# A change to a kernel

A Trainium2 kernel in raw Bass. Each change is traced through the code before it is run; then its result is given, and at the end why.

## The inputs

From the reference program:

~~~python
kernel_name = 'mk_audio_tower_d1_tok_audfeat256_r4_81ca60'
~~~

The reference program's inputs, by name, type and shape:

~~~text
x: float32 [16, 750, 64]
L0_tok_W_in: float32 [2, 64, 64]
L0_tok_b_in: float32 [2, 64]
L0_tok_W_out: float32 [2, 64, 64]
L0_tok_b_out: float32 [2, 64]
L0_tok_core_diag: float32 [64]
L0_tok_conv_filter: float32 [15]
L0_attn_ln_g: float32 [64]
L0_attn_ln_b: float32 [64]
L0_attn_fwd_w_ih: float32 [192, 64]
L0_attn_fwd_w_hh: float32 [192, 64]
L0_attn_fwd_b_ih: float32 [192]
L0_attn_fwd_b_hh: float32 [192]
L0_attn_rev_w_ih: float32 [192, 64]
L0_attn_rev_w_hh: float32 [192, 64]
L0_attn_rev_b_ih: float32 [192]
L0_attn_rev_b_hh: float32 [192]
L0_attn_gate_w: float32 [64, 128]
L0_attn_gate_b: float32 [64]
L0_attn_out_w: float32 [64, 64]
L0_attn_out_b: float32 [64]
L0_ffn_Wq_pk: float32 [64, 512]
L0_ffn_pk_keys: float32 [2, 64, 8, 32]
L0_ffn_Wq: float32 [64, 512]
L0_ffn_keys_table: float32 [32768, 64]
L0_ffn_values_table: float32 [32768, 64]
L0_ffn_Wo: float32 [512, 64]
~~~

## The kernel

This version passes the check below. Parts that the changes do not touch are left out, as marked.

~~~python
from contextlib import ExitStack
import numpy as np
import concourse.bass as bass
from concourse import mybir
ALU = mybir.AluOpType
ACT = mybir.ActivationFunctionType
AX_X = mybir.AxisListType.X
F32 = mybir.dt.float32
U32 = mybir.dt.uint32
B, T_IN, D = 16, 750, 64
TAPS, STRIDE = 15, 2
T = (T_IN - 1) // STRIDE + 1
PAD = TAPS // 2
PAIRS = B // 2
H, K, NK = 8, 16, 64
TT = 125
NT = T // TT
BLK = T_IN // TT
EPS = 1e-5
LOWEST = -3.0e38
HIGHEST = 3.0e38
HK = H * K
SEGMENTS = []
for _a in range(K):
    _nb = K // (_a + 1)
    if SEGMENTS and SEGMENTS[-1][2] == _nb:
        SEGMENTS[-1][1] += 1
    else:
        SEGMENTS.append([_a, 1, _nb])
CAND = sum(na * nb for _, na, nb in SEGMENTS)
PAIR_ROWS = (TT + 1) // 2
GROUP = 7
NG = -(-PAIR_ROWS // GROUP)
GROUPS = [range(g * GROUP, min((g + 1) * GROUP, PAIR_ROWS)) for g in range(NG)]
GH = 4
DH = H - GH
CHUNKS = NK * NK // 128
HALF = CHUNKS // 2
# ... lines 39 to 44 stand in the diff
    ("ident", 128), ("mean", 128), ("vecs", 4 + 3 + TAPS + 3), ("gate_lo", 128), ("gate_hi", 128),
    ("diff_lo", 128), ("diff_hi", 128), ("pick_lo", 128), ("pick_hi", 128), ("outw", 128),
    ("mask8", 8), ("iota", CAND), ("causal", T + TT), ("headoff", GH), ("wq", 512), ("wo", 512),
]
EARLY = [
    ("conv", 4 * TT), ("ones", TT), ("lastbias", 3 * 128),
    ("win0", 128), ("win1", 128), ("wout1", 128), ("wout0", 128), ("wih", 192), ("whh", 192),
    ("bih", 192), ("bhh", 192), ("dirsel", 2 * B), ("wqpkT", 256), ("keys", 1024),
]
HALVES = [("pick", CHUNKS * 128), ("moves", 16 * 128), ("drop", 2 * 128), ("iota_keys", NK * K), ("ident", 128), ("rank", K)]
WIDTH = sum(w for _, w in FIELDS)
EARLY_WIDTH = sum(w for _, w in EARLY)
HALVES_WIDTH = sum(w for _, w in HALVES)
V_BTOK, V_CORE, V_LNG, V_LNB, V_FILT = 0, 4, 5, 6, 7
V_GATEB = V_FILT + TAPS
V_OUTB = V_GATEB + 1
V_EPS = V_OUTB + 1
def fields(tensor, names):
    views, at = {}, 0
    for name, width in names:
        views[name] = tensor[:, at:at + width]
        at += width
    return views
def build(nc, x, pack, early, halves, table, dense, minus, out):
    hu = nc.dram_tensor("rows_in", (2, B, D, T), F32).ap()
    with ExitStack() as ctx:
        cst = ctx.enter_context(nc.sbuf_tensor("cst", [128, WIDTH], F32))
        keymat = ctx.enter_context(nc.sbuf_tensor("keymat", [68, 1024], F32))
        ps = ctx.enter_context(nc.psum_tensor("ps", [128, 8, 512], F32))
        col = fields(cst, FIELDS)
        with ExitStack() as until_mix:
            hist = until_mix.enter_context(nc.sbuf_tensor("hist", [128, T, B], F32))
            resall = until_mix.enter_context(nc.sbuf_tensor("resall", [128, PAIRS, T], F32))
            with ExitStack() as until_gru:
                def sb(name, shape):
                    return until_gru.enter_context(nc.sbuf_tensor(name, shape, F32))
                first = sb("early", [128, EARLY_WIDTH])
                core = sb("core", [128, 1])
                steps = sb("steps", [128, T, 2 * B])
                both = {**col, **fields(first, EARLY)}
                token_mixer(nc, x, (pack, early), (cst, first), both, core, steps, resall, ps)
                states = sb("states", [64, T, 2 * B])
                gru(nc, both, steps, states, ps)
                turn_and_fold(nc, both, states, hist, keymat, ps)
            mix(nc, col, hist, resall, hu, ps)
        attention(nc, col, keymat, halves, table, dense, minus, hu, out, ps)
def token_mixer(nc, x, packs, csts, col, core, steps, resall, ps):
    vec = col["vecs"]
    with ExitStack() as ctx:
        def sb(name, shape):
            return [ctx.enter_context(nc.sbuf_tensor(f"{name}{u}", shape, F32)) for u in range(2)]
        def sem(name):
            return [ctx.enter_context(nc.semaphore(f"a_{name}{u}")) for u in range(2)]
        xin = sb("xin", [TT, BLK, 2, 64])
        xT = sb("xT", [128, T_IN])
        one = sb("layer_a", [128, T_IN])
        two = sb("layer_b", [128, T_IN])
        hin = sb("conv_in", [TT, BLK, 128])
        cen = sb("cen", [TT, 6, 64])
        sq = sb("sq", [TT, 6, 64])
        nrm = sb("nrm", [TT, 6, 64])
        twice = sb("twice_normed", [TT, 6, 64])
        res = sb("res", [TT, 6, 64])
        mean = sb("sum", [TT, 6])
        sd = sb("sd", [TT, 6])
        s_cst, s_setup = (ctx.enter_context(nc.semaphore(n)) for n in ("a_consts_loaded", "a_setup_done"))
        s_x, s_tr, s_xT = sem("x_loaded"), sem("x_transposed"), sem("xT_copied")
        s_l, s_th, s_sq, s_l3 = sem("layer_product"), sem("tanh_done"), sem("squared_by_core"), sem("last_layer_product")
        s_cv, s_sum, s_cen, s_csq = sem("conv_product"), sem("summed"), sem("centred"), sem("centred_squared")
        s_var, s_sd, s_rec, s_nrm = sem("variance"), sem("deviation"), sem("deviation_inverted"), sem("normed")
        s_r, s_rt, s_re = sem("residual"), sem("residual_turned"), sem("residual_copied")
        s_n2, s_nt, s_pa, s_pd = sem("normed_twice"), sem("normed_turned"), sem("low_placed"), sem("high_placed")
        conv = col["conv"].rearrange("p (k q) -> p k q", k=4)
        block = ctx.enter_context(nc.Block())
        @block.sync
        def _(sp):
            for dst, src in zip(csts, packs):
                sp.dma_start(dst[:], src[:]).then_inc(s_cst, 16)
            with sp.Fori(0, PAIRS // 2) as g:
                for u in range(2):
# ... lines 125 to 188 left out
        def _(act):
            act.wait_ge(s_cst, 32)
            nc.scalar.activation(core[:], vec[:, V_CORE:V_CORE + 1], ACT.Abs).then_inc(s_setup, 1)
            with act.Fori(0, PAIRS // 2) as g:
                for k, dst in enumerate((one, two, two)):
# ... lines 194 to 273 left out
def gru(nc, col, steps, states, ps):
# ... lines 275 to 278 left out
    with ExitStack() as ctx:
        def sb(name, shape, dt=F32):
            return ctx.enter_context(nc.sbuf_tensor(name, shape, dt))
        def sem(name):
            return ctx.enter_context(nc.semaphore(name))
# ... lines 284 to 289 left out
        after = sb("n_h", [64, 2, 2 * N])
# ... lines 291 to 295 left out
        which = sb("which", [128, LEN, N], BF16)
        s_b, s_set = sem("g_bias_chain"), sem("g_places_zeroed")
        s_r, s_n, s_z = sem("g_r_product"), sem("g_n_product"), sem("g_z_product")
        s_rs, s_zs, s_ns = sem("g_r_sigmoid"), sem("g_z_sigmoid"), sem("g_n_tanh")
        s_pre, s_omz, s_zh = sem("g_n_before_tanh"), sem("g_one_minus_z"), sem("g_zh")
        s_h, s_st = sem("g_state_moving"), sem("g_state")
        s_kept, s_passed = sem("g_state_kept"), sem("g_passed")
# ... lines 303 to 437 left out
def mix(nc, col, hist, resall, hu, ps):
    vec = col["vecs"]
    with ExitStack() as ctx:
        def sb(name, shape):
            return ctx.enter_context(nc.sbuf_tensor(name, shape, F32))
        def sem(name):
            return ctx.enter_context(nc.semaphore(name))
# ... lines 445 to 451 left out
        s_gp, s_g, s_dp, s_m1, s_m2 = (sem(n) for n in ("m_gate_product", "m_gate", "m_diff_product", "m_gated", "m_mixed"))
        s_op, s_h, s_mp, s_c, s_q = (sem(n) for n in ("m_out_product", "m_h", "m_mean", "m_centred", "m_squared"))
        s_vp, s_sd, s_r, s_u = (sem(n) for n in ("m_variance", "m_deviation", "m_inverted", "m_u"))
        s_st = sem("m_stored")
# ... lines 456 to 467 left out
        def _(pe):
# ... lines 469 to 471 left out
            for i in range(PAIRS + 3):
                if i < PAIRS:
                    if i >= 2:
                        pe.wait_ge(s_g, i - 1)
# ... lines 476 to 499 left out
        def _(act):
            for i in range(PAIRS + 3):
                if i < PAIRS:
                    act.wait_ge(s_gp, i + 1)
                    nc.scalar.activation(gate[:, i, :], ps[:, i % 2, 0:T], ACT.Sigmoid,
                                         bias=vec[:, V_GATEB:V_GATEB + 1]).then_inc(s_g, 1)
# ... lines 506 to 519 left out
        def _(dve):
            for i in range(PAIRS + 3):
                if i < PAIRS:
                    dve.wait_ge(s_g, i + 1)
# ... lines 524 to 554 left out
ITEMS = [(h, c) for h in (7, 0, 1, 2, 3, 4, 5, 6) for c in range(NT)]
OLD = 5 * NT
# ... lines 557 to 559 left out
VALUE_AT = {h: SIM_AT[3 * k] + 1 for k, h in enumerate((7, 0, 1, 2, 3, 4, 5, 6))}
EAT_AT = [u * 56 // (NT * NG) for u in range(NT * NG)]
AHEAD = 4
PART_AT = {1: 3, 2: 19, 3: 35, 0: 48}
def places():
# ... lines 565 to 590 left out
    for c in range(NT):
        for name, cost in SLICES:
# ... lines 593 to 596 left out
            if name == "nwhere_c" and c + 1 < NT:
# ... lines 598 to 607 left out
    for u in range(NT * NG):
# ... lines 609 to 626 left out
def ordinals(units):
    tables = []
    for first in units:
        table = {}
        for kind in ("prologue", "first", "mid", "last", "epilogue"):
            keys = [key for key, at in sorted(first.items(), key=lambda x: x[1]) if present(key, kind)]
            table[kind] = {key: i + 1 for i, key in enumerate(keys)}
        tables.append(table)
    return tables
def attention(nc, cst, keymat, halves, table, dense, minus, hu, out, ps):
    ident = cst["ident"]
    dve_at, act_at, units = places()
    order = ordinals(units)
    size = [{kind: len(table[kind]) for kind in table} for table in order]
    assert max(dve_at.values()) < STEPS and max(max(first.values()) for first in units) < STEPS - 1
    assert all(units[1]["turn", c] >= max(at for first in units for (name, u), at in first.items() if name == "eat" and u // NG == c)
               for c in range(NT))
    query_order = {h: i for i, h in enumerate(sorted(range(0, H, 2), key=lambda h: units[0]["query", h]))}
    value_order = {h: i for i, h in enumerate(sorted(range(H), key=lambda h: units[0]["value", h]))}
    with ExitStack() as ctx:
        BF16 = mybir.dt.bfloat16
        def sb(name, shape, dt=F32):
            return ctx.enter_context(nc.sbuf_tensor(name, shape, dt))
        def sem(name):
            return ctx.enter_context(nc.semaphore(name))
        rows = sb("rows", [128, PAIR_ROWS, 2 * D])
        wmat = sb("wmat", [128, NT, PAIR_ROWS, 8])
        idxT = sb("idxT", [128, NT, PAIR_ROWS], U32)
        kvT = sb("kvT", [128, H, T])
        kvg = sb("kvg", [128, GH, T])
        vout = sb("vout", [TT, H, NT, D])
        kdup = sb("kdup", [68, DH, 2, NK])
        kpart = sb("kpart", [68, DH, 2, 4, NK // 2])
        parts = sb("parts", [128, 2, 2, T], BF16)
        left = sb("left", [128, 2, T])
        dtab = sb("dtab", [128, SLOTS, PIECE * 128])
        half = sb("half", [128, HALVES_WIDTH], BF16)
        ex = sb("ex", [128, 2, 2, T])
        w = sb("w", [128, 2, 2, T])
        u_front, u_dense = sb("u_front", [68, T]), sb("u_dense", [68, T])
        h_now = sb("h_now", [128, T])
        rank_front, rank_dense = sb("rank_front", [128, DH, T], BF16), sb("rank_dense", [128, DH, T], BF16)
        sc = sb("sc", [TT, 16, NK])
        top = sb("top", [TT, 16, K])
        topi = sb("topi", [TT, 16, K], U32)
        topf = sb("topf", [TT, 2, GH, K])
        topb = sb("topb", [TT, 2, DH, K], BF16)
        cs = sb("cs", [TT, H, CAND])
        ci = sb("ci", [TT, GH, CAND])
        fin = sb("fin", [TT, H, K])
        posi = sb("posi", [TT, GH, K], U32)
        posf = sb("posf", [TT, GH, K])
        hot = sb("hot", [TT, 2, K, CAND])
        idxf = sb("idxf", [TT, GH, K])
        idxd = sb("idxd", [TT, 2, GH, K])
        ew = sb("ew", [TT, H, K])
        ewd = sb("ewd", [TT, 2, GH, K])
        esum = sb("esum", [TT, H])
        einv = sb("einv", [TT, GH])
        lnz = sb("lnz", [TT, DH])
        mz = sb("mz", [TT, 68])
        sel = sb("sel", [TT, DH, CAND])
        more = sb("more", [TT, DH, 4])
        wgt = sb("wgt", [TT, DH, 2, K], BF16)
        eq = sb("eq", [TT, 2, NK, K], BF16)
        eq4 = sb("eq4", [TT, DH, 2, NK, 4], BF16)
        qt = sb("qt", [128, H, T])
        sm = sb("sm", [TT, 2, T])
        prob = sb("prob", [TT, 2, T])
        probT = sb("probT", [TT, 2, T])
        dg = sb("dg", [TT, 2, TT])
        mx = sb("mx", [TT, 3, len(ITEMS)])
        osb = sb("osb", [TT, NT, D])
        hv = fields(half, HALVES)
        pick = hv["pick"].rearrange("p (c k) -> p c k", c=CHUNKS)
        moves = hv["moves"].rearrange("p (r b k) -> p r b k", r=8, b=2)
        drop = hv["drop"].rearrange("p (b k) -> p b k", b=2)
        s_pt, s_hi, s_mid, s_lo = (sem(n) for n in ("d_part_product", "d_part_high", "d_part_middle", "d_part_low"))
        s_kdup, s_blank = sem("d_keys_placed"), sem("c_unused_rows_zeroed")
        s_half, s_passed = sem("c_halves_loaded"), sem("c_passed")
        s_row, s_h = sem("c_rows_loaded"), sem("c_residual_loaded")
        s_piece = [sem(f"c_piece_loaded{i}") for i in range(SLOTS)]
        s_cur = sem("c_row_promoted")
        s_X, s_D, s_ex, s_w, s_main, s_acc = (sem(n) for n in ("d_exponent", "d_rank_sum", "d_exp", "d_weight", "d_product", "d_head_copied"))
        s_empty = [sem("c_bank5_emptied"), sem("c_bank6_emptied")]
        s_fs, s_fs2, s_fk = sem("c_score_product"), sem("c_score_product2"), sem("c_scores_used")
        s_fd = sem("c_front_vector_chain")
        s_few, s_fexp, s_es, s_ln = sem("c_exponents_ready"), sem("c_exponentials"), sem("c_sums_ready"), sem("c_sums_logged")
# ... lines 715 to 720 stand in the diff
        s_o, s_osb, s_out = sem("c_out_summed"), sem("c_out_copied"), sem("c_out_stored")
        block = ctx.enter_context(nc.Block())
        def run(eng, front, promote, begin, step):
            for p in range(STEPS):
                front(p, "prologue", 0, 0)
            begin(0, "prologue")
            def batch(n, kind):
                for p in range(STEPS):
                    step(p, kind, n)
                    if p == 1:
                        promote(n, "prologue" if kind == "first" else "mid")
                    if kind != "last":
                        front(p, kind, n + 1, n * NT + NT)
            batch(0, "first")
            with eng.Fori(0, B - 2) as i:
                batch(i + 1, "mid")
            batch(B - 1, "last")
            for p in range(TURN_AT[OLD] + 1):
                step(p, "epilogue", B)
        def nothing(*_):
            pass
        def is_first(f, upto):
            return isinstance(f, int) and f < upto
        def emptied(which, kind, n, key, before=0):
            sz = size[which]
            after_first = sz["prologue"] + sz["first"]
            rank = order[which][kind][key] - before
            if kind == "prologue":
                return rank
            if kind == "first":
                return sz["prologue"] + rank
            if kind == "epilogue":
                return after_first + (B - 2) * sz["mid"] + sz["last"] + rank
            return n * sz["mid"] + (after_first - sz["mid"] + rank)
        def items(at, p, kind):
            return [m for m in range(len(ITEMS)) if at[m] == p and present(("sim", m), kind)]
        def count(n, m):
            return n * len(ITEMS) + (m - OLD)
        def here(which, p, kind):
            return [key for key, at in units[which].items() if at == p and present(key, kind)]
        def settle(eng):
            eng.sem_inc(s_passed, 1)
        @block.sync
        def _(sp):
            def row(b):
                sp.dma_start(u_front[0:64, :], hu[1, bass.ds(b, 1)].rearrange("o d t -> (o d) t")).then_inc(s_row, 16)
            def piece(i):
                h, part = i // 4, slice((i % 4) * PIECE * 128, (i % 4 + 1) * PIECE * 128)
                sp.dma_start(dtab[:, i % SLOTS, :], dense[h, :, part]).then_inc(s_piece[i % SLOTS], 16)
            def store(n):
                sp.wait_ge(s_osb, n)
                dst = out[bass.ds(n - 1, 1)].rearrange("o (c t) d -> t (o c) d", c=NT)
                sp.dma_start(dst, osb[:]).then_inc(s_out, 16)
            def batch(n, kind):
                sp.wait_ge(s_cur, n + 1)
                sp.dma_start(h_now[0:64], hu[0, bass.ds(n, 1)].rearrange("o d t -> (o d) t")).then_inc(s_h, 16)
                if kind != "last":
                    sp.wait_ge(s_X, n * STEPS + AHEAD)
                    row(n + 1)
                for i in range(4 * DH):
                    if i == 11 and kind != "first":
                        store(n)
                    if not (kind == "last" and i + SLOTS >= 4 * DH):
                        sp.wait_ge(s_main, n * STEPS + 4 * (i + 1))
                        piece((i + SLOTS) % (4 * DH))
            sp.dma_start(kdup[64:68], minus.rearrange("r h (j k) -> r h j k", j=2)).then_inc(s_kdup, 16)
            row(0)
            for i in range(SLOTS):
                piece(i)
            batch(0, "first")
            with sp.Fori(0, B - 2) as i:
                batch(i + 1, "mid")
            batch(B - 1, "last")
            store(B)
            sp.wait_ge(s_out, 16 * (B + 1))
        @block.gpsimd
        def _(pool):
            for blank in (u_front[64:68], keymat[64:68], kpart[64:68], h_now[64:128], qt[64:128]):
                nc.gpsimd.memset(blank, 0.0).then_inc(s_blank, 1)
            pool.dma_start(half[:], halves[:]).then_inc(s_half, 16)
            with pool.Fori(0, B) as n:
                for c in range(NT):
                    pool.wait_ge(s_fT, n * NT + (c + 1))
# ... lines 804 to 815 stand in the diff
            def mm(out_, lhsT, rhs, start=True, stop=True, open_bank=False):
                return nc.tensor.matmul(out_, lhsT, rhs, start=start, stop=stop, skip_group_check=open_bank)
            nc.tensor.nop().then_inc(s_rf, NG)
            pe.wait_ge(s_half, 16)
            pe.wait_ge(s_kdup, 16 + 4)
            pe.wait_ge(s_blank, 5)
            def free(which, kind, n, key):
                if not (kind == "prologue" and order[which][kind][key] == 1):
                    pe.wait_ge(s_empty[which], emptied(which, kind, n, key, before=1))
            def front(p, kind, b, f0):
                n = b - 1
                for which in range(2):
                    for key in here(which, p, kind):
                        name, c = key
                        f = f0 + c
                        if name == "score":
                            free(0, kind, n, key)
                            pe.wait_ge(s_row, b * 16 + 16)
                            mm(ps[0:TT, 5, :], u_front[:, c * TT:(c + 1) * TT], keymat[:, 0:512]).then_inc(s_fs, 1)
                        if name == "score2":
                            free(1, kind, n, key)
                            pe.wait_ge(s_row, b * 16 + 16)
                            mm(ps[0:TT, 6, :], u_front[:, c * TT:(c + 1) * TT], keymat[:, 512:1024]).then_inc(s_fs2, 1)
                        if name == "part" and c < 2:
                            part(c, kind, n)
                        if name == "rank":
                            free(1, kind, n, key)
                            pe.wait_ge(s_eq, f + 1)
                            for h in range(DH):
                                for a in range(4):
                                    last = mm(ps[:, 6, h * TT:(h + 1) * TT], eq4[:, h, :, :, a].rearrange("p s k -> p (s k)"),
                                              hv["ident"][0:TT, 0:TT], start=(a == 0), stop=(a == 3))
                            last.then_inc(s_rk, 1)
                        if name == "turn":
                            free(1, kind, n, key)
                            pe.wait_ge(s_fi, f + 1)
                            nc.tensor.transpose(ps[0:68, 6, 0:TT], mz[:], ident[0:TT, 0:TT])
                            nc.tensor.transpose(ps[:, 6, 128:128 + TT], idxd[:].rearrange("p s h k -> p (s h k)"), ident[0:TT, 0:TT])
                            nc.tensor.transpose(ps[:, 6, 256:256 + TT], ewd[:].rearrange("p s h k -> p (s h k)"),
                                                ident[0:TT, 0:TT]).then_inc(s_ft, 1)
            def exponent(n, p):
                h, half, r = p // HALF, p % HALF // 8, p % 8
                if r == 0:
                    pe.wait_ge(s_lo, n * (2 * DH) + (2 * h + half + 1))
                if p == AHEAD:
                    pe.wait_ge(s_cur, n + 1)
                if not (isinstance(n, int) and n == 0 and p == 0):
                    pe.wait_ge(s_ex, n * STEPS + p)
                u = u_front if p < AHEAD else u_dense
                for j in range(2):
                    if r == 0 and half == 1:
                        mm(ps[:, j, 0:T], drop[:, j, :], parts[:, h % 2, 0, :], start=False, stop=True, open_bank=True)
                    if r == 0 and half == 0:
                        mm(ps[:, j, 0:T], kdup[:, h].rearrange("p j k -> p (j k)"), u[:, :], start=True, stop=True, open_bank=True)
                    last = mm(ps[:, j, 0:T], moves[:, r, j, :], parts[:, h % 2, half, :], start=False, stop=True, open_bank=True)
                last.then_inc(s_X, 1)
            def part(i, kind, n):
                h, half = i // 2, i % 2
                free(half, kind, n, ("part", i))
                if h == 0:
                    pe.wait_ge(s_row, n * 16 + 32)
                    pe.wait_ge(s_um, n * NT + NT + 2)
                else:
                    pe.wait_ge(s_cur, n + 1)
                u = u_front if h == 0 else u_dense
                mm(ps[:, 5 + half, 0:T], kpart[:, h, half].rearrange("p a k -> p (a k)"), u[:, :]).then_inc(s_pt, 1)
            def ranks(n, p):
                if not (isinstance(n, int) and n == 0 and p == 0):
                    pe.wait_ge(s_w, n * STEPS + p)
                rank = rank_front if p < AHEAD else rank_dense
                for j in range(2):
                    last = mm(ps[:, 2 + j, 0:T], pick[:, (p % HALF) * 2 + j, :], rank[:, p // HALF, :])
                last.then_inc(s_D, 1)
            def product(n, p):
                if p % 4 == 0:
                    pe.wait_ge(s_piece[p // 4 % SLOTS], n * (16 * DH) + 16 * (p // 4 // SLOTS + 1))
                pe.wait_ge(s_w, n * STEPS + (p + 1))
                if p % HALF == 0:
                    pe.wait_ge(s_acc, n * DH + (p // HALF + 1))
                for j in range(2):
                    at = (p % 4) * 2 + j
                    last = mm(ps[:, 4, 0:T], dtab[:, (p // 4) % SLOTS, at * 128:(at + 1) * 128], w[:, p % 2, j, :],
                              start=(p % HALF == 0 and j == 0), stop=(p % HALF == HALF - 1 and j == 1))
                last.then_inc(s_main, 1)
            def gathered(u, kind, n):
                c, g = u // NG, u % NG
                which = 0 if ("eat", u) in units[0] else 1
# ... lines 903 to 910 stand in the diff
            def kv_ready(h, n):
                if h == H - 1:
                    pe.wait_ge(s_acc, n * DH + 1)
                elif h >= GH:
                    pe.wait_ge(s_acc, n * DH + (h - GH + 2))
                else:
                    pe.wait_ge(s_kg, n)
            def query(h, kind, n):
                free(0, kind, n, ("query", h))
                settle(pe)
                mm(ps[:, 5, 0:T], cst["wq"][0:68, h * D:(h + 2) * D], u_dense[:, :]).then_inc(s_aq, 1)
            def value(h, kind, n):
                free(0, kind, n, ("value", h))
                kv_ready(h, n)
                for c in range(NT):
                    last = mm(ps[0:TT, 5, c * D:(c + 1) * D], kvT[:, h, c * TT:(c + 1) * TT],
                              cst["wo"][:, h * D:(h + 1) * D])
                last.then_inc(s_av, 1)
            def sim(m, kind, n):
                h, c = ITEMS[m]
                free(0, kind, n, ("sim", m))
                kv_ready(h, n)
                mm(ps[0:TT, 5, 0:(c + 1) * TT], qt[:, h, c * TT:(c + 1) * TT], kvT[:, h, 0:(c + 1) * TT]).then_inc(s_s, 1)
            def turn_probs(m, kind, n):
                h, c = ITEMS[m]
                free(1, kind, n, ("turn_probs", m))
                pe.wait_ge(s_dg, count(n, m) + 1)
                for j in range(c + 1):
                    last = mm(ps[0:TT, 6, j * TT:(j + 1) * TT], prob[:, m % 2, j * TT:(j + 1) * TT], dg[:, m % 2, :])
                last.then_inc(s_tp, 1)
            def weigh(m, kind, n):
                h, c = ITEMS[m]
                pe.wait_ge(s_empty[1], emptied(1, kind, n, ("turn_probs", m)))
                if c == 0:
                    pe.wait_ge(s_empty[0], emptied(0, kind, n, ("value", h)))
                if m == OLD:
                    pe.wait_ge(s_h, n * 16 + 16)
                    if kind != "first":
                        pe.wait_ge(s_osb, n)
                    mm(ps[0:TT, 7, 0:NT * D], cst["causal"][:, 0:TT], cst["wq"][:, 0:NT * D], start=True, stop=False)
                    for j in range(NT):
                        mm(ps[0:TT, 7, j * D:(j + 1) * D], h_now[:, j * TT:(j + 1) * TT], ident[:, 0:D], start=False, stop=False)
                for j in range(c + 1):
                    last = mm(ps[0:TT, 7, c * D:(c + 1) * D], probT[:, m % 2, j * TT:(j + 1) * TT], vout[:, h, j, :],
                              start=False, stop=(m == OLD - 1 and j == c))
                if m == OLD - 1:
                    last.then_inc(s_o, 1)
            def ready(b, kind):
                pe.wait_ge(s_row, b * 16 + 16)
                pe.wait_ge(s_um, b * NT + NT)
                pe.wait_ge(s_empty[1], emptied(1, kind, b - 1, ("rank", NT - 1)))
            def begin(b, kind):
                ready(b, kind)
                exponent(b, 0)
                ranks(b, 0)
            def step(p, kind, n):
                following = (n, p + 1) if p + 1 < STEPS else (n + 1, 0)
                dense = kind != "epilogue" and not (kind == "last" and p + 1 == STEPS)
                if dense:
                    if p + 1 == STEPS:
                        ready(n + 1, kind)
                    exponent(*following)
                if p >= 1 and kind != "epilogue":
                    product(n, p - 1)
                if p == 0 and kind != "first":
                    product(n - 1, STEPS - 1)
                if dense:
                    ranks(*following)
                for name, i in here(0, p, kind) + here(1, p, kind):
                    if name == "sim":
                        sim(i, kind, n)
                    if name == "query":
                        query(i, kind, n)
                    if name == "value":
                        value(i, kind, n)
                    if name == "turn_probs":
                        turn_probs(i, kind, n)
                    if name == "part" and i >= 2:
                        part(i, kind, n)
                    if name == "eat":
# ... lines 991 to 995 left out
        def _(act):
# ... lines 997 to 1008 left out
            def front(p, kind, b, f0):
# ... lines 1010 to 1037 left out
                for c in range(NT):
# ... lines 1039 to 1045 left out
            def promote(b, kind):
                act.wait_ge(s_row, b * 16 + 16)
                act.wait_ge(s_empty[1], emptied(1, kind, b - 1, ("rank", NT - 1)))
                act.wait_ge(s_um, b * NT + NT)
# ... lines 1050 to 1059 left out
            def gathered(u, n):
                c, g = u // NG, u % NG
                which = 0 if ("eat", u) in units[0] else 1
                act.wait_ge(s_rf, n * (NT * NG) + (u + NG + 1))
                t0, t1 = GROUPS[g][0], GROUPS[g][-1] + 1
# ... lines 1065 to 1073 left out
            def value(h, n):
                act.wait_ge(s_av, n * H + (value_order[h] - 4))
                nc.scalar.copy(vout[:, h].rearrange("p c d -> p (c d)"), ps[0:TT, 5, 0:NT * D]).then_inc(s_empty[0], 1)
# ... lines 1077 to 1090 left out
            def step(p, kind, n):
# ... lines 1092 to 1114 left out
                if p == TURN_AT[OLD - 1] + 2 and kind != "first":
                    act.wait_ge(s_o, n)
                    act.wait_ge(s_out, n * 16)
                    nc.scalar.copy(osb[:].rearrange("p c d -> p (c d)"), ps[0:TT, 7, 0:NT * D]).then_inc(s_osb, 1)
# ... lines 1119 to 1125 left out
        def _(dve):
# ... lines 1127 to 1152 left out
            def front(p, kind, b, f0):
# ... lines 1154 to 1160 left out
                for c in range(NT):
# ... lines 1162 to 1198 left out
                    for name, _ in SLICES:
                        if name not in now:
                            continue
                        if name == "max_a":
# ... lines 1203 to 1205 left out
                            settle(dve)
# ... lines 1207 to 1209 left out
                        if name == "where_a":
                            linked()
                            settle(dve)
# ... lines 1213 to 1223 left out
                        if name == "next_a":
                            linked()
                            settle(dve)
# ... lines 1227 to 1229 left out
                        if name == "nwhere_a":
                            linked()
                            settle(dve)
# ... lines 1233 to 1251 left out
                        if name == "best":
                            linked()
                            settle(dve)
                            best8(cs, fin, range(H), 0, True)
                        if name == "best_where":
                            linked()
                            settle(dve)
# ... lines 1259 to 1261 left out
                        if name == "best_next":
                            linked()
                            settle(dve)
                            best8(cs, fin, range(H), 1, True)
                        if name == "best_last":
                            linked()
                            settle(dve)
# ... lines 1269 to 1340 left out
                    if dve_at["turned", c] == p:
                        dve.wait_ge(s_um, f + 1)
                        if not is_first(f, NT):
                            dve.wait_ge(s_rf, f * NG - NG)
# ... lines 1345 to 1357 left out
            def mask(m, kind, n):
# ... lines 1359 to 1363 left out
                settle(dve)
# ... lines 1365 to 1496 left out
~~~

## The check

Each version is built for the chip and then run in the instruction-level simulator with its race detector on. The run must end, and the outputs must be finite and agree with the reference within bounds. A version can fail by a data race, a semaphore race, a deadlock, NaN or inf, wrong values, a read of memory that it has not written, or a refusal by the build. The simulator fills memory that was never written with NaN and refuses most reads of bytes that still belong to an earlier tile.

## Change 1, to the kernel above

~~~diff
--- before.py
+++ after.py
@@ -39,6 +39,7 @@
 STEPS = DH * HALF
 PIECE = 8
 SLOTS = 4
+BURST = 4
 HEADS = NT * H
 LEN = 15
 FIELDS = [
@@ -715,6 +716,7 @@
         s_eq, s_rk = sem("c_rank_ones"), sem("c_rank_product")
         s_fi, s_ft, s_um, s_fT = sem("c_indices_and_weights"), sem("c_turned"), sem("c_max_rows_copied"), sem("c_turned_copied")
         s_g = [sem(f"c_gathered{g}") for g in range(NG)]
+        s_gl = [sem(f"c_gathered_last{g}") for g in range(NG)]
         s_rf, s_kg = sem("c_row_slots_used"), sem("c_kv_promoted")
         s_av, s_aq = sem("c_vout_product"), sem("c_q_product")
         s_s, s_e, s_ri, s_dg, s_tp = (sem(n) for n in ("c_sim", "c_exp", "c_sum_inverted", "c_scaled_identity", "c_probs_turned"))
@@ -804,12 +806,15 @@
                     for g in range(NG):
                         pool.wait_ge(s_rf, n * (NT * NG) + (c * NG + g + 1))
                         settle(pool)
-                        for t in GROUPS[g]:
+                        share = 16 * (len(GROUPS[g]) - 2)
+                        for i, t in enumerate(GROUPS[g]):
+                            if i == BURST:
+                                pool.wait_ge(s_g[g], n * (NT * share) + (c * share + 16 * BURST - 16))
+                                settle(pool)
                             nc.gpsimd.indirect_dma_start(
                                 out=rows[:, t, :], out_offset=None, in_=table[:, :],
                                 in_offset=bass.IndirectOffsetOnAxis(ap=idxT[:, c, t:t + 1], axis=0),
-                            ).then_inc(s_g[g], 16)
-                        share = 16 * len(GROUPS[g])
+                            ).then_inc(s_gl[g] if i in (BURST - 1, len(GROUPS[g]) - 1) else s_g[g], 16)
                         pool.wait_ge(s_g[g], n * (NT * share) + (c + 1) * share)
         @block.tensor
         def _(pe):
@@ -903,8 +908,9 @@
                 free(which, kind, n, ("eat", u))
                 if g == 0:
                     pe.wait_ge(s_fT, n * NT + (c + 1))
-                share = 16 * len(GROUPS[g])
+                share = 16 * (len(GROUPS[g]) - 2)
                 pe.wait_ge(s_g[g], n * (NT * share) + (c + 1) * share)
+                pe.wait_ge(s_gl[g], n * (NT * 32) + (c + 1) * 32)
                 for i, t in enumerate(GROUPS[g]):
                     last = mm(ps[:, 5 + which, i * 8:(i + 1) * 8], rows[:, t, :], wmat[:, c, t, :])
                 last.then_inc(s_rf, 1)
~~~

### Trace

1. The hunks in order.
 - Constants: `BURST = 4` is added.
 - Semaphores: `s_gl`, one per group, is added beside `s_g`.
 - Pool loop: `share` becomes `16 * (len(GROUPS[g]) - 2)`. At `i == BURST` there is a new wait on `s_g[g]` and a `settle`. Rows `BURST - 1` and `len - 1` now increment `s_gl[g]`. The buffers are `rows` and `idxT`.
 - PE `gathered`: the same new `share`, plus a wait on `s_gl[g]`, before the reads of `rows`.

2. Sizes. `T = 749 // 2 + 1 = 375`, so `NT = 3`. `PAIR_ROWS = 126 // 2 = 63` and `NG = 9`, so every group has exactly 7 rows with no short last group. `i` runs 0 to 6. Rows 3 and 6 go to `s_gl[g]`; rows 0, 1, 2, 4 and 5 go to `s_g[g]`. Per group and chunk, `s_g` gains 80 and `s_gl` gains 32. `share = 16 * 5 = 80` matches, and the literal 32 in the PE wait matches two transfers.

3. Can the middle wait be met by the wrong increments? It asks for `n * 240 + (c * 80 + 48)`. At n=0, c=0 it asks for 48. The DMAs issued on `s_g[g]` by then are rows 0, 1 and 2, giving at most 48; row 3 went to the other semaphore. Rows 4 and 5 are issued only afterwards. The value 48 therefore means that all three full completions arrived. The Trainium skill (DMA page) warns that two DMAs in flight on one semaphore can fill each other's partial counts, which is harmless when the wait is for the total of everything issued. At n=5, c=1 the wait is 1200 + 80 + 48 = 1328. The base 1280 is what 16 earlier chunks of 80 give, and the preceding end-of-group wait had already seen it. This closes.

4. The end-of-group Pool wait is `n * 240 + (c + 1) * 80`. All five DMAs on `s_g[g]` have been issued and no sixth exists, so it is exact. At the last trip, n=15, c=2, it is 3600 + 240 = 3840 = 48 * 80. It is reachable.

5. Row 6 may still be in flight when Pool leaves the group, since Pool never waits on `s_gl`. Can the next chunk's rows 3 and 6 add to `s_gl[g]` before PE has met its wait for the current one? Pool first passes `pool.wait_ge(s_rf, n * (NT * NG) + (c * NG + g + 1))`. `s_rf` starts at 9 from the PE nop.
 - n=0, c=0: the bound is g+1, at most 9, met at once. It is the first use.
 - n=0, c=1, g=0: the bound is 10, so one eat is done, namely u=0, which is c=0, g=0. PE reached that eat only after `s_gl[0] >= 32`.
 - n=1, c=0, g=4: the bound is 32, so 23 eats are done, the last being u=22, which is c=2, g=4. PE had waited for `s_gl[4] >= 96`.
 - n=15, c=2, g=8: the bound is 405 + 27 = 432, so 423 eats are done. That includes chunk c=1's g=8 eat of this batch, number 15 * 27 + 18 = 423.
 In each case PE's wait on that group's `s_gl` precedes Pool's next increment of it. The two increments of one round may land in either order, but only their sum, 32, is waited for. PE's wait on `s_g[g]` is ordered by the same chain. No semaphore race follows.

6. Could PE read `rows[:, t, :]` before rows 3 or 6 land? `gathered` waits on `s_g[g]` for all five and on `s_gl[g]` at `n * 96 + (c + 1) * 32`. For n=0, c=0 that is 32, reachable only by both full completions. For n=1, c=0 it is 128 = 4 * 32. The wait stands before the `mm` loop, so all 7 rows are present.

7. Can a gather overwrite `rows` while PE reads it, or meet an older gather into the same slot? `last.then_inc(s_rf, 1)` sits on the last matmul, and the Trainium skill (PSUM page) says that matmuls complete in program order. Pool waits for that count before reissuing into group g's rows. PE had already observed both semaphores, so the old row 3 and row 6 writes are ordered before the new ones through PE. Distinct rows within a group never overlap. This closes without the Pool-side wait.

8. The index operand is more exposed. Row 6 reads `idxT[:, c, t:t + 1]` and may be outstanding after Pool moves on. The `turned` place on DVE waits `dve.wait_ge(s_rf, f * NG - NG)`. For f=3 that is 18, nine eats, which is all of chunk 0. Chunk 3 reuses slot c=0, and those nine eats each followed the `s_gl` and `s_g` waits. For f=4 it is 27, 18 eats, covering chunk 1. The gathers' index reads therefore end before DVE passes. The stores behind this wait are in left-out lines; any that another engine makes to `idxT` cannot be checked here.

9. Does the new pair of waits make a cycle? The middle wait depends only on DMAs already issued. PE's extra wait depends on rows 3 and 6, which Pool issues before its end-of-group wait and without needing the current group's eat. Of the eats, Pool needs only those up to the earlier chunk's. No cycle arises. A trip with `i == BURST` exists in every group because 4 < 7.

10. The new instructions' neighbours: `pool.wait_ge` is followed by `settle(pool)`, which adds to `s_passed`; no printed line waits on `s_passed`. The following indirect DMA keeps its operands, engine and increment of 16. Its conditional target is chosen in Python from `i`, so it is fixed at build.

11. Resources. The printed attention semaphores come to 58 before the change and 67 after, against the 256 on the core, of which some are reserved. No SBUF or PSUM is added. In-flight depth: formerly up to seven gathers within one group. Now row 6 could stay open into the next group, since Pool never waits on `s_gl`. The skill warns of too many descriptors in the carveout but states no count for this form. The middle wait reduces what is open inside a group, so this remains a small residual doubt.

12. End of kernel: the last `s_gl` wait by PE, at 15 * 96 + 96 = 1536 = 48 * 32, covers every `s_gl` DMA, so none is left unobserved. Left-out users of `s_g` with the old 112 per chunk would break. The printed ACT `gathered` and DVE `turned` use `s_rf` instead, and nothing printed shows another reader of `s_g`.

13. Weighing. The counts 48, 80 and 32 are exact, and each reuse is gated by an eat that follows both waits. The riskiest new access is the row 6 gather that outlives Pool's group wait. It is closed by `pe.wait_ge(s_gl[g], n * (NT * 32) + (c + 1) * 32)` together with the `s_rf` waits on Pool and DVE. The forecast is a pass, with left-out lines and descriptor depth as the remaining doubt.

Verdict before the run: it passes the check (chance of passing: 87 in 100).

### Result

The version passed the check. It also gave the right result on a Trainium2 chip.

## Why change 1 passed

A near version failed with a semaphore race:

~~~text
SemaphoreRace: Pool (I-2863) waits for semaphore $215 c_gathered0 >= 48, which can be met by Pool (I-2848) (incremented it to 16), Pool (I-2851) (incremented it to 32), Pool (I-2854) (incremented it to 48) and also by Pool (I-2851) (incremented it to 32), Pool (I-2854) (incremented it to 48), Pool (I-2857) (incremented it to 64): on hardware the wait may pass after either.
~~~

From that version to this one:

~~~diff
--- before.py
+++ after.py
@@ -717,4 +717,5 @@
         s_fi, s_ft, s_um, s_fT = sem("c_indices_and_weights"), sem("c_turned"), sem("c_max_rows_copied"), sem("c_turned_copied")
         s_g = [sem(f"c_gathered{g}") for g in range(NG)]
+        s_gl = [sem(f"c_gathered_last{g}") for g in range(NG)]
         s_rf, s_kg = sem("c_row_slots_used"), sem("c_kv_promoted")
         s_av, s_aq = sem("c_vout_product"), sem("c_q_product")
@@ -806,5 +807,5 @@
                         pool.wait_ge(s_rf, n * (NT * NG) + (c * NG + g + 1))
                         settle(pool)
-                        share = 16 * len(GROUPS[g])
+                        share = 16 * (len(GROUPS[g]) - 2)
                         for i, t in enumerate(GROUPS[g]):
                             if i == BURST:
@@ -814,6 +815,6 @@
                                 out=rows[:, t, :], out_offset=None, in_=table[:, :],
                                 in_offset=bass.IndirectOffsetOnAxis(ap=idxT[:, c, t:t + 1], axis=0),
-                            ).then_inc(s_g[g], 16)
-                        pool.wait_ge(s_g[g], n * (NT * share) + (c * share + share - 16))
+                            ).then_inc(s_gl[g] if i in (BURST - 1, len(GROUPS[g]) - 1) else s_g[g], 16)
+                        pool.wait_ge(s_g[g], n * (NT * share) + (c + 1) * share)
         @block.tensor
         def _(pe):
@@ -908,6 +909,7 @@
                 if g == 0:
                     pe.wait_ge(s_fT, n * NT + (c + 1))
-                share = 16 * len(GROUPS[g])
+                share = 16 * (len(GROUPS[g]) - 2)
                 pe.wait_ge(s_g[g], n * (NT * share) + (c + 1) * share)
+                pe.wait_ge(s_gl[g], n * (NT * 32) + (c + 1) * 32)
                 for i, t in enumerate(GROUPS[g]):
                     last = mm(ps[:, 5 + which, i * 8:(i + 1) * 8], rows[:, t, :], wmat[:, c, t, :])
~~~

The weakest place is the wait inside a group at `i == BURST`, `16 * BURST - 16` = 48 at n=0, c=0. In the near version all seven rows incremented `s_g[g]`. Four gathers (64) were issued before that wait, so 48 could come from different sets. The message names this: I-2848, I-2851, I-2854, or I-2851, I-2854, I-2857. Its group-end wait also asked for `share - 16` of 112, six of seven; that race is likely but was not reported.

Here `.then_inc(s_gl[g] if i in (BURST - 1, len(GROUPS[g]) - 1) else s_g[g], 16)` moves rows 3 and 6 away. Only rows 0, 1, 2 stand on `s_g[g]` at the wait, so 48 is their whole total, and the end wait of 80 is all five. Rows 3 and 6 are covered by PE's `pe.wait_ge(s_gl[g], n * (NT * 32) + (c + 1) * 32)`, and Pool's `s_rf` wait keeps the next chunk's increments behind it.

The rule comes from the message: a wait must not be meetable by different increments. The DMA page supports it: gathers in flight finish independently and share counts. Whether the near version's early pass would harm a chip was not run; PE there still waited for all seven.

The trace in hindsight. The forecast was right. Step 3 decided it: "The DMAs issued on `s_g[g]` by then are rows 0, 1 and 2, giving at most 48". Step 5 closed the reuse of `s_gl[g]`. The counts recompute: 1328, 3840 = 48 * 80, 1536 = 48 * 32, 423 eats, 58 and 67 semaphores. Steps 5, 7 and 8 assume that PE issues the eats in ascending u; the final placement in `places()` is left out. Step 8 names the left-out stores to `idxT`, and step 12 the left-out users of `s_g`; the simulator pass closes both for the checker. The chip's right result settles the descriptor doubt of step 11 for that run only.

To carry over. When a wait is placed among several gathers in flight, check that its value equals the total of every increment issued on that semaphore so far, or that each increment it leaves out is ordered after the wait or after the increments it counts. Where some gathers are moved to a second semaphore, check that the consumer is ordered after the gathers on both, for example by its own wait on each or through another engine that waited, and that the producer's next increment of either is ordered after that wait or after the increments it counts.
